# A change to a kernel

A Trainium2 kernel in raw Bass. Each change is traced through the code before it is run; then its result is given, and at the end why.

## The inputs

The reference program's inputs, by name, type and shape:

~~~text
x: float32 [16, 128, 256]
ctx_1024: float32 [16, 128, 256]
L0_xattn_Wq: float32 [256, 256]
L0_xattn_bq: float32 [256]
L0_xattn_Wk: float32 [256, 256]
L0_xattn_bk: float32 [256]
L0_xattn_Wv: float32 [256, 256]
L0_xattn_bv: float32 [256]
L0_xattn_Wo: float32 [256, 256]
L0_xattn_bo: float32 [256]
L0_ffn_q_w: float32 [256, 256]
L0_ffn_k_w: float32 [256, 256]
L0_ffn_v_w: float32 [256, 256]
L0_ffn_out_w: float32 [256, 256]
L0_ffn_gate_w: float32 [256, 256]
L0_ffn_gate_b: float32 [256]
L0_ffn_scale_w: float32 [16, 16]
L0_ffn_n1_g: float32 [256]
L0_ffn_n1_b: float32 [256]
L0_ffn_n2_g: float32 [256]
L0_ffn_n2_b: float32 [256]
L0_ffn_moe_gate_w: float32 [256, 8]
L0_ffn_moe_gate_b: float32 [8]
L0_ffn_w1: float32 [8, 256, 512]
L0_ffn_b1: float32 [8, 512]
L0_ffn_ln_g: float32 [8, 512]
L0_ffn_ln_b: float32 [8, 512]
L0_ffn_w2: float32 [8, 512, 256]
L0_ffn_b2: float32 [8, 256]
L0_ffn_res_scale: float32 [8]
L1_xattn_Wq: float32 [256, 256]
L1_xattn_bq: float32 [256]
L1_xattn_Wk: float32 [256, 256]
L1_xattn_bk: float32 [256]
L1_xattn_Wv: float32 [256, 256]
L1_xattn_bv: float32 [256]
L1_xattn_Wo: float32 [256, 256]
L1_xattn_bo: float32 [256]
L1_ffn_W: float32 [32, 256, 256]
L1_ffn_b: float32 [32, 256]
L1_ffn_ids: int32 [8]
L1_ffn_weights: float32 [8]
~~~

## The kernel

This version passes the check below. Parts that the changes do not touch are left out, as marked.

~~~python
from contextlib import ExitStack
import numpy as np
import concourse.bass as bass
from concourse import mybir
F32 = mybir.dt.float32
BF16 = mybir.dt.bfloat16
I32 = mybir.dt.int32
U32 = mybir.dt.uint32
ALU = mybir.AluOpType
ACT = mybir.ActivationFunctionType
AX = mybir.AxisListType
P = 128
B, D, H, HD = 16, 256, 16, 16
C = D // P
SLOTS = 4
NI = B // SLOTS
G, HG = 4, 4
E, F = 8, 512
FC = F // P
TILES = B * P // P + E - 1
XSLOTS = 4
ADAPTERS, K_ADAPT = 32, 8
VW = 32
# ... lines 24 to 31 stand in the diff
    if isinstance(value, int) and value <= 0:
        return
    eng.wait_ge(sem, value)
class Chain:
    def __init__(self, eng, sem):
        self.eng, self.sem, self.base, self.k, self.turn, self.per = eng, sem, 0, 0, 0, 0
    def start(self, turn, per):
        self.base, self.k, self.turn, self.per = self.base + self.k, 0, turn, per
    def end(self, turns):
        assert self.k == self.per, (self.k, self.per)
        self.base, self.k, self.turn, self.per = self.base + turns * self.per, 0, 0, 0
    def mark(self, ins):
        ins.then_inc(self.sem, 1)
        self.k += 1
    def join_by(self, spare):
        self.join()
# ... lines 48 to 83 stand in the diff
            return None
        turn = i + q // per
        return q % SLOTS, attns[q % per // SLOTS], turn
    def part(q, k):
        if q < 0 or (first and q < 0) or (last and q >= per + SLOTS):
            return []
        slot, turn, names = q % SLOTS, i + q // per, between[q % per // SLOTS][k]
        old = [] if (first and q < SLOTS) else names[0]
        new = [] if (last and q >= per) else names[1]
# ... lines 93 to 118 stand in the diff
    with ctx:
        def sb(name, shape, dt=F32):
            return ctx.enter_context(nc.sbuf_tensor(name, shape, dt))
        def sem(name):
            return ctx.enter_context(nc.semaphore(name))
        ps = ctx.enter_context(nc.psum_tensor("ps", [P, 8, 512], F32))
        bank = [ps[:, n, :] for n in range(8)]
        SC = [bank[0], bank[1]]
        PT = [bank[2], bank[3]]
        M = bank[4:8]
# ... lines 129 to 141 left out
        r_o = sb("r_o", [P, D])
# ... lines 143 to 145 left out
        r_n2 = sb("r_n2", [P, 2, D])
# ... lines 147 to 155 left out
        minus_half = sb("minus_half", [P, 1])
        x_all = sb("x_all", [P, B, D])
# ... lines 158 to 162 left out
        pts = sb("pts", [P, 2, HG * P])
# ... lines 164 to 178 left out
        (xcur, c_in, xn, srcT, qk, vaug, qkT, gate, tmp) = map(list, zip(*[
            carve(arena[u], [D, D, D, 2 * D, 2 * D, H * VW, 2 * D, D, 2 * D]) for u in range(SLOTS)]))
# ... lines 181 to 183 left out
        stats = [sb(f"stats{u}", [P, 6]) for u in range(XSLOTS)]
        mv = [sb(f"mv{u}", [P, 2]) for u in range(XSLOTS)]
        veps = [sb(f"veps{u}", [P, 1]) for u in range(XSLOTS)]
        rstd = [sb(f"rstd{u}", [P, 1]) for u in range(XSLOTS)]
        spare = [sb(f"spare{u}", [P, 1]) for u in range(XSLOTS)]
        rsum = [sb(f"rsum{u}", [P, H]) for u in range(SLOTS)]
        rowscale = [sb(f"rowscale{u}", [P, H]) for u in range(SLOTS)]
        rz = [sb(f"rz{u}", [P, H]) for u in range(SLOTS)]
# ... lines 192 to 228 left out
        x_loaded = [sem(f"x_loaded{u}") for u in range(SLOTS)]
        c_loaded = [sem(f"c_loaded{u}") for u in range(SLOTS)]
# ... lines 231 to 240 left out
        ready = [sem(f"ready{u}") for u in range(SLOTS)]
        full = [sem(f"full{u}") for u in range(SLOTS)]
        var_ready = [sem(f"var_ready{u}") for u in range(SLOTS)]
        rstd_ready = [sem(f"rstd_ready{u}") for u in range(SLOTS)]
        kexp_ready = sem("kexp_ready")
        z_ready = [sem(f"z_ready{u}") for u in range(SLOTS)]
        ez_ready = [sem(f"ez_ready{u}") for u in range(SLOTS)]
        kept = [sem(f"kept{u}") for u in range(SLOTS)]
# ... lines 249 to 251 left out
        turned = sem("turned")
        copied = sem("copied")
        mixed = sem("mixed")
        y_done = [sem(f"y_done{u}") for u in range(SLOTS)]
        y_stored = [sem(f"y_stored{u}") for u in range(SLOTS)]
# ... lines 257 to 265 left out
            for name in ("tile_in", "tile_full", "tile_ready", "tile_var", "tile_rstd", "tile_cols", "tile_out", "tile_stored"))
        dve_own2 = sem("dve_own2")
# ... lines 268 to 281 stand in the diff
                if g == 0:
                    pool.wait_ge(ready[u], product(core))
                    if not (isinstance(n, int) and n < 2):
                        pool.wait_ge(scored, groups(n, G - 1) - 2 * G)
                c, h0 = g // 2, (g % 2) * HG
                keys = qkT[u][:, D + c * P:D + (c + 1) * P]
                pool.tensor_tensor(kexp[:, u % 2, g * HG:(g + 1) * HG, :], keys.unsqueeze(1).broadcast_to([P, HG, P]),
                                   headmask[:, h0:h0 + HG].unsqueeze(2).broadcast_to([P, HG, P]),
                                   ALU.mult).then_inc(kexp_ready, 1)
            def keep(u, dst, src, b, value, saved):
                pool.wait_ge(ready[u], value)
                pool.tensor_copy(dst[:, bass.ds(b, 1), :].rearrange("p a d -> p (a d)"), src).then_inc(kept[u], 1)
            def step(name, core, st):
                if name == "expand":
                    return expand(core, st)
# ... lines 297 to 318 stand in the diff
                                   gate[u]).then_inc(y_stored[u], 16)
            return step
        def core_number(core):
            u, a, i = core
            if a == 2:
                return i * SLOTS + (u + 2 * SLOTS * NI)
            return i * (2 * SLOTS) + (a * SLOTS + u)
        def groups(n, g):
            return n * G + (g + 1)
# ... lines 328 to 330 left out
        def pe_steps(pe):
            def transposes(dst, srcs):
                for n, s in enumerate(srcs):
                    last = pe.transpose(dst[:, n * P:(n + 1) * P], s, ident[:, :])
# ... lines 335 to 337 left out
            def project(dst, xT, w):
                for c in range(C):
                    last = pe.matmul(dst, xT[:, c * P:(c + 1) * P], w[:, c, :], start=(c == 0), stop=(c == C - 1))
                return last
            def core_step(name, core, g):
                u, a, i = core
                n = core_number(core)
                if name == "scores":
                    if g == 0:
                        pe.wait_ge(ready[u], product(core))
                    pe.wait_ge(kexp_ready, groups(n, g))
                    wait(pe, exped, groups(n, g) - 2)
# ... lines 350 to 356 left out
                elif name == "turn":
                    pe.wait_ge(exped, groups(n, g))
                    wait(pe, copied, groups(n, g) - 2)
                    transposes(PT[g % 2], [prob[:, g, j * P:(j + 1) * P] for j in range(HG)]).then_inc(turned, 1)
                elif name == "mix":
                    pe.wait_ge(copied, groups(n, g))
                    for j in range(HG):
                        last = pe.matmul(M[u][VW * j:VW * (j + 1), g * P:(g + 1) * P], vaug[u][:, g * HG + j, :],
                                         pts[:, g % 2, j * P:(j + 1) * P], start=True, stop=True)
                    last.then_inc(mixed, 1)
            def step(name, core, st):
                if core is not None:
                    return core_step(name, core, st)
                u, i = st
                m = M[u]
                def start(k):
# ... lines 373 to 379 stand in the diff
                    pe.wait_ge(c_loaded[u], at(i, 16, 15))
                    transposes(m, halves(c_in[u]) + halves(xn[u])).then_inc(full[u], 1)
                elif name == "a_kv":
                    start(1)
                    project(m, srcT[u][:, 0:D], w_kv).then_inc(full[u], 1)
                elif name == "a_q":
# ... lines 386 to 390 left out
                elif name == "b_o":
                    start(5)
                    transposes(m, halves(ots[u])).then_inc(full[u], 1)
                elif name == "b_oT":
                    start(6)
                    transposes(m, halves(o_tok[u])).then_inc(full[u], 1)
# ... lines 397 to 403 stand in the diff
                    start(9)
                    project(m, srcT[u][:, 0:D], w_qk2).then_inc(full[u], 1)
                elif name == "b_v":
                    start(10)
                    project(m[:, 0:D], srcT[u][:, 0:D], w_v2).then_inc(full[u], 1)
                elif name == "b_qkT":
# ... lines 410 to 423 left out
                elif name == "c_out":
                    start(17)
                    project(m[:, 0:D], oT[u], w_out).then_inc(full[u], 1)
                elif name == "c_x1T":
                    start(18)
                    transposes(m, halves(tmp[u][:, 0:D])).then_inc(full[u], 1)
# ... lines 430 to 436 stand in the diff
                elif name == "d_kv":
                    start3(1)
                    project(m, srcT[u][:, 0:D], w_kv).then_inc(full[u], 1)
                elif name == "d_q":
# ... lines 441 to 445 left out
                elif name == "e_o":
                    start3(5)
                    transposes(m, halves(ots[u])).then_inc(full[u], 1)
                elif name == "e_oT":
                    start3(6)
                    transposes(m, halves(o_tok[u])).then_inc(full[u], 1)
# ... lines 452 to 458 stand in the diff
                    start3(9)
                    project(m[:, 0:D], srcT[u][:, 0:D], w_mix).then_inc(full[u], 1)
            return step
        def act_steps(act):
            def core_step(name, core, g):
                u, a, i = core
                n = core_number(core)
                if name == "scores":
                    act.wait_ge(maxed, groups(n, g))
                    wait(act, turned, groups(n, g) - G)
                    for j in range(HG):
                        h = g * HG + j
                        last = act.activation(prob[:, g, j * P:(j + 1) * P], SC[g % 2][:, j * P:(j + 1) * P], ACT.Exp,
# ... lines 472 to 477 stand in the diff
            def step(name, core, st):
                if core is not None:
                    return core_step(name, core, st)
                u, i = st
                m = M[u]
# ... lines 483 to 495 stand in the diff
                elif name == "b_v":
                    act.wait_ge(full[u], at(i, STEP1 - 2, 9))
# ... lines 498 to 504 stand in the diff
                    copy_out(oT[u], D, 12)
                elif name == "c_gate":
                    act.wait_ge(z_ready[u], at(i, 2, 1))
                    act.activation(tmp[u][:, D:2 * D], tmp[u][:, 0:D], ACT.Exp, scale=-1.0).then_inc(ez_ready[u], 1)
                elif name == "c_gT":
# ... lines 510 to 534 stand in the diff
                own.mark(dve.tensor_scalar(e, e, 1.0, 1.0 / scale, ALU.add, ALU.mult))
                own.join()
                return dve.reciprocal(dst, e)
            def attention_out(u, dst):
                o = heads(M[u], VW)
                own.mark(dve.reciprocal(rsum[u][:, :], o[:, :, HD]))
                own.join()
                dve.tensor_tensor(heads(dst, HD), o[:, :, 0:HD],
                                  rsum[u][:, :].unsqueeze(2).broadcast_to([P, H, HD]), ALU.mult).then_inc(ready[u], 1)
            def core_step(name, core, g):
                u, a, i = core
                n = core_number(core)
                if name == "scores":
                    dve.wait_ge(scored, groups(n, g))
                    hs = slice(g * HG, (g + 1) * HG)
                    own.mark(dve.tensor_reduce(nbias[:, hs], SC[g % 2].rearrange("p (h k) -> p h k", h=HG), AX.X, ALU.max, negate=True))
                    own.join()
                    if a == 1:
# ... lines 553 to 562 stand in the diff
                u, i = st
                m = M[u]
                def taken(k):
# ... lines 566 to 575 stand in the diff
                    own.mark(dve.tensor_tensor(xcur[u], xcur[u], r_o[:, :], ALU.add))
                    own.mark(dve.tensor_tensor(qk[u][:, D:2 * D], m[:, 0:D], r_kv[:, 0:D], ALU.add))
                    dve.tensor_tensor(vaug[u][:, :, 0:HD], heads(m[:, D:2 * D], HD), heads(r_kv[:, D:2 * D], HD), ALU.add).then_inc(ready[u], 1)
                elif name == "a_q":
                    taken(2)
                    dve.tensor_tensor(qk[u][:, 0:D], m[:, 0:D], r_q[:, :], ALU.add).then_inc(ready[u], 1)
# ... lines 582 to 584 left out
                elif name == "b_res":
# ... lines 586 to 589 left out
                    norm_stats(u, xcur[u])
                elif name == "b_norm":
                    normalize(u, xn[u], xcur[u], at(i, LN1, 1)).then_inc(ready[u], 1)
                elif name == "b_scale":
                    dve.wait_ge(ready[u], at(i, STEP1, 10))
                    if not (isinstance(i, int) and i == 0):
# ... lines 596 to 602 stand in the diff
                elif name == "c_o":
                    taken(11)
                    attention_out(u, gate[u])
                elif name == "c_gate":
                    taken(13)
                    dve.tensor_tensor(tmp[u][:, 0:D], m[:, 0:D], r_gate[:, :], ALU.add).then_inc(z_ready[u], 1)
                elif name == "c_gate2":
                    dve.wait_ge(ez_ready[u], at(i, 2, 1))
                    own.mark(sigmoid_of(tmp[u][:, 0:D], tmp[u][:, D:2 * D], 1.0))
                    own.join()
                    dve.tensor_tensor(gate[u], gate[u], tmp[u][:, 0:D], ALU.mult).then_inc(ready[u], 1)
# ... lines 614 to 618 left out
                elif name == "c_norm":
# ... lines 620 to 623 left out
                    dve.tensor_tensor(tmp[u][:, 0:D], tmp[u][:, 0:D], r_n1[:, 1, :], ALU.add).then_inc(ready[u], 1)
                elif name == "c_logits":
                    taken(17)
                    own.mark(dve.tensor_tensor(logits[:, bass.ds(slot_bn(i, u), 1), :].rearrange("p a e -> p (a e)"),
                                               m[:, 0:E], r_route[:, :], ALU.add))
                elif name == "d_moe":
                    b = slot_bn(i, u)
                    row = lambda a: a[:, bass.ds(b, 1), :].rearrange("p a d -> p (a d)")
# ... lines 632 to 654 stand in the diff
                    taken3(2)
                    own.mark(dve.tensor_tensor(qk[u][:, 0:D], m[:, 0:D], r_q[:, :], ALU.add))
                    own.join()
                elif name == "d_rope":
# ... lines 659 to 669 left out
                    dve.tensor_tensor(qk[u], qk[u], tmp[u], ALU.add).then_inc(ready[u], 1)
# ... lines 671 to 673 left out
                elif name == "e_res":
                    taken3(6)
                    own.join()
                    own.mark(dve.tensor_tensor(xcur[u], m[:, 0:D], xcur[u], ALU.add))
# ... lines 678 to 684 stand in the diff
                    own.join()
                    taken3(8)
                    wait(dve, y_stored[u], at(i, 16, -1))
                    dve.tensor_tensor(gate[u], m[:, 0:D], xcur[u], ALU.add).then_inc(y_done[u], 1)
            return step
        W0_ALL = 16 * 16
        with nc.Block() as block:
            @block.sync
            def _(sp):
                def load_rows(u, i):
# ... lines 695 to 699 left out
                    sp.dma_start(xcur[u], t["x"][bass.ds(b, 1), :, :].rearrange("a p d -> p (a d)")).then_inc(x_loaded[u], 16)
                    sp.dma_start(c_in[u], t["ctx"][bass.ds(b, 1), :, :].rearrange("a p d -> p (a d)")).then_inc(c_loaded[u], 16)
# ... lines 702 to 708 left out
                for dst, name in ((w_o, "w_o"), (w_qk2, "w_qk2"), (w_v2, "w_v2"), (w_gate, "w_gate"),
                                  (w_out, "w_out"), (w_route, "w_route")):
                    sp.dma_start(dst[:, :, :], t[name].rearrange("(c p) n -> p c n", p=P)).then_inc(weights0, 16)
                for dst, name, n in ((r_o, "r_o", D), (r_gate, "r_gate", D), (r_scale, "r_scale", D),
                                     (r_route, "r_route", E)):
                    sp.dma_start(dst[:, :], bc_row(name, n)).then_inc(weights0, 16)
                sp.dma_start(r_n1[:, :, :].rearrange("p a d -> p (a d)"), bc_row("r_n1", 2 * D)).then_inc(weights0, 16)
                sp.dma_start(r_n2[:, :, :].rearrange("p a d -> p (a d)"), bc_row("r_n2", 2 * D)).then_inc(weights0, 16)
# ... lines 717 to 731 left out
                sp.wait_ge(turned, 2 * SLOTS * NI * G)
                sp.dma_start(b1_all, bc_row("b1", E * F)).then_inc(rows2, 16)
                sp.dma_start(b2_all, bc_row("b2", E * D)).then_inc(rows2, 16)
                for u in range(2, SLOTS):
                    sp.wait_ge(full[u], NI * (STEP1 - 2))
                    sp.wait_ge(kept[u], 2 * NI)
                for e in range(E):
                    sp.dma_start(w2[:, :, e * D:(e + 1) * D], t["w2"][e].rearrange("(c p) n -> p c n", p=P)).then_inc(down_loaded, 16)
                for dst, name in ((w_kv, "w_kv3"), (w_q, "w_q3"), (w_o, "w_o3")):
                    sp.dma_start(dst[:, :, :], t[name].rearrange("(c p) n -> p c n", p=P)).then_inc(weights3, 16)
                for dst, name, n in ((r_kv, "r_kv3", 2 * D), (r_q, "r_q3", D), (r_o, "r_o3", D)):
                    sp.dma_start(dst[:, :], bc_row(name, n)).then_inc(weights3, 16)
            @block.gpsimd
            def _(pool):
# ... lines 746 to 766 left out
                own.mark(pool.tensor_scalar(iota_j[:, :], iota_i[:, 0:B], float(P), None, ALU.mult))
                own.join()
                for u in range(SLOTS):
                    own.mark(pool.memset(vaug[u], 0.0))
# ... lines 771 to 778 stand in the diff
                    pool.wait_ge(kept[u], 2 * NI)
                for b in range(B):
                    pool.indirect_dma_start(out=sorted_x[:, :], out_offset=bass.IndirectOffsetOnAxis(ap=pos_u[:, b:b + 1], axis=0),
                                            in_=x1_all[:, b, :], in_offset=None).then_inc(scattered, 16)
                pool.wait_ge(scattered, 16 * B)
# ... lines 784 to 796 stand in the diff
            def _(dve):
                dve.memset(top8[:, :, :], 0.0).then_inc(zero_ready, 1)
# ... lines 799 to 805 stand in the diff
                for b in range(B):
# ... lines 807 to 810 left out
                dve.tensor_tensor(small[:, 0, :], top8[:, :, 1], top8[:, :, 0], ALU.subtract).then_inc(z_ready[0], 1)
# ... lines 812 to 816 left out
                dve.wait_ge(ez_ready[0], 2 * NI + 1)
# ... lines 818 to 870 left out
        with nc.Block() as block:
            @block.sync
            def _(sp):
                def turn(i, n):
                    for s in range(n):
                        wait(sp, tile_out[s], i)
                        sp.dma_start(xe[s], sorted_x[bass.ds((i * XSLOTS + s) * P, P), :]).then_inc(tile_in[s], 16)
                run_tiles(sp, turn)
            @block.gpsimd
            def _(pool):
                def turn(i, n):
                    for s in range(n):
                        pool.wait_ge(tile_var[s], i + 1)
                        pool.tensor_tensor(rstd[s][:, :], veps[s][:, :], minus_half[:, :], ALU.pow).then_inc(tile_rstd[s], 1)
                    for s in range(n):
                        pool.wait_ge(tile_out[s], i + 1)
                        pool.dma_start(sorted_y[bass.ds((i * XSLOTS + s) * P, P), :], ye[s]).then_inc(tile_stored[s], 16)
# ... lines 888 to 895 left out
            def _(pe):
                pe.wait_ge(weights2, 16 * (5 + E))
                def turn(i, n):
                    for s in range(n):
                        pe.wait_ge(tile_in[s], at(i, 16, 15))
                        wait(pe, tile_out[s], i)
                        for c in range(C):
                            last = pe.transpose(bank[s][:, c * P:(c + 1) * P], xe[s][:, c * P:(c + 1) * P], ident[:, :])
                        last.then_inc(tile_full[s], 1)
                    for s in range(n):
                        e = pe.value_load(texp_i[0:1, bass.ds(i * XSLOTS + s, 1)], min_val=0, max_val=E - 1)
                        pe.wait_ge(tile_ready[s], at(i, 3, 0))
                        for c in range(C):
                            last = pe.matmul(bank[s], xeT[s][:, c * P:(c + 1) * P], w1[:, c, bass.ds(e * F, F)],
                                             start=(c == 0), stop=(c == C - 1))
                        last.then_inc(tile_full[s], 1)
                    for s in range(n):
                        pe.wait_ge(tile_ready[s], at(i, 3, 1))
                        for c in range(FC):
                            last = pe.transpose(bank[s][:, c * P:(c + 1) * P], hid[s][:, c * P:(c + 1) * P], ident[:, :])
                        last.then_inc(tile_full[s], 1)
                    if isinstance(i, int) and i == 0:
                        pe.wait_ge(down_loaded, 16 * E)
                    for s in range(n):
                        e = pe.value_load(texp_i[0:1, bass.ds(i * XSLOTS + s, 1)], min_val=0, max_val=E - 1)
                        pe.wait_ge(tile_ready[s], at(i, 3, 2))
                        for c in range(FC):
                            last = pe.matmul(bank[s][:, 0:D], hT[s][:, c * P:(c + 1) * P], w2[:, c, bass.ds(e * D, D)],
                                             start=(c == 0), stop=(c == FC - 1))
                        last.then_inc(tile_full[s], 1)
                run_tiles(pe, turn)
            @block.scalar
            def _(act):
                def turn(i, n):
                    for s in range(n):
                        act.wait_ge(tile_full[s], at(i, 4, 0))
                        act.copy(xeT[s], bank[s][:, 0:D]).then_inc(tile_ready[s], 1)
                    for s in range(n):
                        act.wait_ge(tile_full[s], at(i, 4, 2))
                        act.wait_ge(tile_cols[s], i + 1)
                        for c in range(FC):
                            last = act.activation(hT[s][:, c * P:(c + 1) * P], bank[s][:, c * P:(c + 1) * P], ACT.Gelu,
                                                  bias=ecol[s][:, 1, c:c + 1], scale=ecol[s][:, 0, c:c + 1])
                        last.then_inc(tile_ready[s], 1)
                run_tiles(act, turn)
            @block.vector
            def _(dve):
# ... lines 943 to 945 left out
                def turn(i, n):
                    for s in range(n):
                        e = dve.value_load(texp_i[0:1, bass.ds(i * XSLOTS + s, 1)], min_val=0, max_val=E - 1)
                        dve.wait_ge(tile_full[s], at(i, 4, 1))
                        own.mark(dve.tensor_tensor(hid[s], bank[s], b1_all[:, bass.ds(e * F, F)], ALU.add))
                        own.join()
                        own.mark(dve.bn_stats(stats[s][:, :], hid[s]))
                        own.join_by(spare[s][:, :])
                        own.mark(dve.bn_aggr(mv[s][:, :], stats[s][:, :]))
                        own.join()
                        dve.tensor_scalar(veps[s][:, :], mv[s][:, 1:2], EPS, None, ALU.add).then_inc(tile_var[s], 1)
                        own.mark(dve.tensor_copy(ers[s][:, :], rs_row[:, bass.ds(e, 1)]))
                        dve.tensor_copy(ecol[s][:, :, :], gcol[:, :, bass.ds(e, 1), :].rearrange("p a o c -> p a (o c)")).then_inc(tile_cols[s], 1)
                    for s in range(n):
                        dve.wait_ge(tile_rstd[s], i + 1)
                        dve.tensor_scalar(hid[s], hid[s], mv[s][:, 0:1], rstd[s][:, :], ALU.subtract, ALU.mult).then_inc(tile_ready[s], 1)
                    for s in range(n):
                        e = dve.value_load(texp_i[0:1, bass.ds(i * XSLOTS + s, 1)], min_val=0, max_val=E - 1)
                        dve.wait_ge(tile_full[s], at(i, 4, 3))
                        wait(dve, tile_stored[s], at(i, 16, -1))
                        own.mark(dve.tensor_tensor(ye[s], bank[s][:, 0:D], b2_all[:, bass.ds(e * D, D)], ALU.add))
                        own.join()
                        dve.scalar_tensor_tensor(out=ye[s], in0=ye[s], scalar=ers[s][:, 0:1], in1=xe[s],
                                                 op0=ALU.mult, op1=ALU.add).then_inc(tile_out[s], 1)
# ... lines 970 to 975 left out
        with nc.Block() as block:
            @block.sync
            def _(sp):
                def load_context(u, i):
                    if not (isinstance(i, int) and i == 0):
                        sp.wait_ge(ready[u], at(i, STEP3, 1, NI * STEP1 - STEP3))
                    sp.dma_start(c_in[u], t["ctx"][bass.ds(slot_bn(i, u), 1), :, :].rearrange("a p d -> p (a d)")).then_inc(c_loaded[u], 16)
                for u in range(SLOTS):
                    load_context(u, 0)
                for k in range(K_ADAPT):
                    a = sp.value_load(ids_i[0:1, k:k + 1], min_val=0, max_val=ADAPTERS - 1)
                    sp.dma_start(w_adapt[:, k, :].rearrange("p (c n) -> p c n", c=C),
                                 t["w_adapt"][bass.ds(a, 1), :, :].rearrange("o (c p) n -> p (o c) n", p=P)).then_inc(adapters, 16)
                    sp.dma_start(b_adapt[:, k, :], t["b_adapt"][bass.ds(a, 1), :].broadcast_to([P, D])).then_inc(adapters, 16)
# ... lines 990 to 992 left out
                for u in range(SLOTS):
                    sp.wait_ge(y_stored[u], 16 * NI)
            @block.gpsimd
            def _(pool):
                own = Chain(pool, pool_own3)
                for u in range(SLOTS):
                    own.mark(pool.memset(vaug[u], 0.0))
# ... lines 1000 to 1014 stand in the diff
                own = Chain(dve, dve_own3)
                dve.wait_ge(adapters, 2 * 16 * K_ADAPT)
                mix = w_mix[:, :, :].rearrange("p c n -> p (c n)")
                for k in range(K_ADAPT):
# ... lines 1019 to 1024 left out
                    ins = dve.scalar_tensor_tensor(out=mix, in0=w_adapt[:, k, :], scalar=wts[:, k:k + 1], in1=mix,
                                                   op0=ALU.mult, op1=ALU.add)
                    if k == K_ADAPT - 1:
                        ins.then_inc(mix_ready, 1)
                    else:
                        own.mark(ins)
# ... lines 1031 to 1037 stand in the diff
    x = {k: np.asarray(v) for k, v in inputs.items()}
    half = HD // 2
# ... lines 1040 to 1066 left out
~~~

## The check

Each version is built for the chip and then run in the instruction-level simulator with its race detector on. The run must end, and the outputs must be finite and agree with the reference within bounds. A version can fail by a data race, a semaphore race, a deadlock, NaN or inf, wrong values, a read of memory that it has not written, or a refusal by the build. The simulator fills memory that was never written with NaN and refuses most reads of bytes that still belong to an earlier tile.

## Change 1, to the kernel above

~~~diff
--- before.py
+++ after.py
@@ -24,8 +24,8 @@
 EPS = 1e-5
 MASKED = -1e30
 STEP1, STEP3 = 20, 10
-PER_TURN1, PER_TURN3 = 124, 116
-LN1, LN3 = 3, 3
+PER_TURN1, PER_TURN3 = 124, 100
+LN1, LN3 = 3, 2
 def at(i, per, k, base=0):
     return i * per + (base + k + 1)
 def wait(eng, sem, value):
@@ -48,36 +48,44 @@
         self.mark(self.eng.memset(spare, 0.0))
     def join(self):
         self.eng.wait_ge(self.sem, self.turn * self.per + (self.base + self.k))
-def interval(core, following, sides, expand):
-    steps = []
-    if core is not None:
-        steps = [("turn", core, 0), ("scores", core, 2), ("mix", core, 0), ("turn", core, 1), ("scores", core, 3),
-                 ("mix", core, 1), ("turn", core, 2), ("first", following, 0), ("mix", core, 2), ("turn", core, 3),
-                 ("first", following, 1), ("mix", core, 3)]
-    elif following is not None:
-        steps = [("first", following, 0), ("first", following, 1)]
-    steps = [("scores" if n == "first" else n, c, g) for n, c, g in steps if c is not None]
-    side = []
-    for k in range(max(map(len, sides))):
-        side += [x[k] for x in sides if k < len(x)]
-        if k == len(sides[0]) - 1 and expand is not None:
-            side += [("expand", expand, g) for g in range(G)]
-    if core is None:
-        return side + steps
-    out, given = [], 0
-    for n, s in enumerate(steps):
-        out.append(s)
-        upto = min(len(side), (n + 1) * len(side) // len(steps) + 2)
-        out += side[given:upto]
-        given = upto
-    return out
 SIDE_CA = ((["c_o", "c_oT", "c_gate", "c_gate2", "c_gT"], []),
-           (["c_out", "c_norm", "c_x1T", "c_logits"], ["a_norm", "a_norm2"]),
+           (["c_out", "c_norm", "c_x1T", "c_logits"], ["a_stat", "a_norm", "a_T"]),
            ([], ["a_kv", "a_q", "a_qkT"]))
-SIDE_B = (([], ["b_o", "b_oT", "b_res"]), ([], ["b_norm", "b_qk", "b_v"]), ([], ["b_scale", "b_qkT"]))
-SIDE_ED = ((["e_o", "e_oT", "e_res", "e_norm"], []), (["e_ffn"], ["d_moe", "d_norm", "d_norm2"]),
-           ([], ["d_kv", "d_q", "d_rope", "d_qkT"]))
-def turn_steps(i, first, last, attns, between):
+SIDE_B = (([], ["b_o", "b_oT", "b_res"]), ([], ["b_norm", "b_T", "b_qk", "b_v"]), ([], ["b_scale", "b_qkT", "b_scale2"]))
+SIDE_ED = ((["e_o", "e_oT", "e_res", "e_norm"], []), (["e_T", "e_ffn"], ["d_stat", "d_norm", "d_T", "d_kv"]),
+           ([], ["d_q", "d_rope", "d_qkT"]))
+SIDE_D0 = ["d_moe", "d_n2"]
+WINDOWS = ((0.3, 1.0), (0.0, 1.0), (0.0, 0.5), (0.3, 1.0))
+COST = {"scores": 1.07, "turn": 0.43, "mix": 0.32, "a_T": 0.43, "a_kv": 1.71, "a_q": 0.86, "a_qkT": 0.43, "b_o": 0.43,
+        "b_oT": 0.21, "b_res": 0.86, "b_T": 0.21, "b_qk": 1.71, "b_v": 0.86, "b_qkT": 0.43, "c_o": 0.43, "c_oT": 0.21,
+        "c_gate": 0.86, "c_gT": 0.21, "c_out": 0.86, "c_x1T": 0.21, "c_logits": 0.86, "d_T": 0.43, "d_kv": 1.71,
+        "d_q": 0.86, "d_qkT": 0.43, "e_o": 0.43, "e_oT": 0.21, "e_res": 0.86, "e_T": 0.21, "e_ffn": 0.86}
+AFTER = {("pool", "a_stat"): 0.7, ("pool", "b_res"): 0.8, ("pool", "c_out"): 0.8,
+         ("pool", "d_moe"): 1.1, ("pool", "d_n2"): 0.4, ("pool", "d_stat"): 0.7, ("pool", "e_res"): 0.8,
+         ("act", "scores"): 0.9, ("act", "c_gate"): 0.45, ("act", "b_scale"): 0.7, ("pool", "e_ffn"): 0.6}
+def interval(core, before, following, sides):
+    steps = [("turn", core, 0), ("scores", core, 2), ("mix", before, 3), ("turn", core, 1), ("scores", core, 3),
+             ("mix", core, 0), ("turn", core, 2), ("scores", following, 0), ("mix", core, 1), ("turn", core, 3),
+             ("scores", following, 1), ("mix", core, 2)]
+    placed = [((n + 0.5) / len(steps), s) for n, s in enumerate(steps) if s[1] is not None]
+    for names, (start, end) in zip(sides, WINDOWS):
+        placed += [(start + (end - start) * (k + 0.4) / len(names), s) for k, s in enumerate(names)]
+    if following is not None:
+        placed += [(0.5 + 0.1 * g, ("expand", following, g)) for g in range(G)]
+    return [s for _, s in sorted(placed, key=lambda p: p[0])]
+def order_of(engine, steps):
+    if engine == "pe":
+        return steps
+    now, keyed, slot_time = 0.0, [], {}
+    for s in steps:
+        now += COST.get(s[0], 0.0)
+        if s[1] is None:
+            due = slot_time[s[2][0]] = max(now + 0.05, slot_time.get(s[2][0], 0.0))
+        else:
+            due = now + 0.05
+        keyed.append((due + AFTER.get((engine, s[0]), 0.0), s))
+    return [s for _, s in sorted(keyed, key=lambda k: k[0])]
+def turn_steps(i, first, last, attns, between, extra=None):
     per = len(attns) * SLOTS
     def core_of(q):
         if (q < 0 and first) or (q >= per and last):
@@ -93,26 +101,30 @@
         return [(n, None, (slot, turn - 1)) for n in old] + [(n, None, (slot, turn)) for n in new]
     out = []
     for q in range(-3 if first else 0, per + 3 if last else per):
-        sides = [part(q + 3 - k, k) for k in (2, 1, 0)]
-        out += interval(core_of(q), core_of(q + 1) if q >= -1 else None, sides, core_of(q + 1) if q >= -1 else None)
+        sides = [part(q + 3 - k, k) for k in range(3)]
+        if extra and not (last and q + 3 >= per):
+            slot, turn = (q + 3) % SLOTS, i + (q + 3) // per
+            sides.append([(n, None, (slot, turn)) for n in extra])
+        out += interval(core_of(q), core_of(q - 1) if (q > 0 or not first) else None,
+                        core_of(q + 1) if q >= -1 else None, sides)
     return out
 def turn1(i, first, last):
     return turn_steps(i, first, last, (0, 1), (SIDE_CA, SIDE_B))
 def turn3(i, first, last):
-    return turn_steps(i, first, last, (2,), (SIDE_ED,))
-def run_turns(eng, order, step, chain=None, per=0):
+    return turn_steps(i, first, last, (2,), (SIDE_ED,), SIDE_D0)
+def run_turns(eng, name, turn, step, chain=None, per=0):
     for body, turns in ((0, 1), (1, NI - 2), (2, 1)):
         if body == 1:
             with eng.Fori(1, NI - 1) as i:
                 if chain:
                     chain.start(i - 1, per)
-                for s in order(i, False, False):
+                for s in order_of(name, turn(i, False, False)):
                     step(*s)
                 if chain:
                     chain.end(turns)
         else:
             i = 0 if body == 0 else NI - 1
-            for s in order(i, body == 0, body == 2):
+            for s in order_of(name, turn(i, body == 0, body == 2)):
                 step(*s)
 def build(nc, t):
     ctx = ExitStack()
@@ -268,14 +280,20 @@
         dve_own3 = sem("dve_own3")
         pool_own3 = sem("pool_own3")
         mix_ready = sem("mix_ready")
+        normed = [sem(f"normed{u}") for u in range(SLOTS)]
+        shifted = [sem(f"shifted{u}") for u in range(SLOTS)]
+        row_norm = [(mv[u], veps[u], rstd[u], var_ready[u], rstd_ready[u]) for u in range(SLOTS)]
+        block_norm = [(sb(f"mv_b{u}", [P, 2]), sb(f"veps_b{u}", [P, 1]), sb(f"rstd_b{u}", [P, 1]),
+                       sem(f"var_ready_b{u}"), sem(f"rstd_ready_b{u}")) for u in range(SLOTS)]
         def slot_bn(i, u):
             return i * SLOTS + u
         def bc_row(name, n):
             return t[name].rearrange("(a n) -> a n", a=1).broadcast_to([P, n])
-        def pool_steps(pool):
-            def rstd_step(u, n):
-                pool.wait_ge(var_ready[u], n)
-                pool.tensor_tensor(rstd[u][:, :], veps[u][:, :], minus_half[:, :], ALU.pow).then_inc(rstd_ready[u], 1)
+        def pool_steps(pool, own):
+            def rstd_step(u, n, norm=row_norm):
+                mv, veps, rstd, var_ready, rstd_ready = norm[u]
+                pool.wait_ge(var_ready, n)
+                pool.tensor_tensor(rstd[:, :], veps[:, :], minus_half[:, :], ALU.pow).then_inc(rstd_ready, 1)
             def expand(core, g):
                 u, _, _ = core
                 n = core_number(core)
@@ -297,22 +315,31 @@
                 if core is not None:
                     return
                 u, i = st
-                if name == "a_norm":
+                if name == "a_stat":
                     rstd_step(u, at(i, LN1, 0))
                 elif name == "b_res":
                     rstd_step(u, at(i, LN1, 1))
-                elif name == "b_norm":
+                elif name == "b_T":
                     keep(u, x_all, xcur[u], slot_bn(i, u), at(i, STEP1, 8), None)
                 elif name == "c_out":
                     rstd_step(u, at(i, LN1, 2))
-                elif name == "c_norm":
+                elif name == "c_x1T":
                     keep(u, x1_all, tmp[u][:, 0:D], slot_bn(i, u), at(i, STEP1, 18), None)
                 elif name == "d_moe":
+                    rstd_step(u, i + 1, block_norm)
+                elif name == "d_n2":
+                    x = tmp[u][:, 0:D]
+                    pool.wait_ge(normed[u], i + 1)
+                    own.mark(pool.tensor_tensor(x, x, r_n2[:, 0, :], ALU.mult))
+                    own.join()
+                    own.mark(pool.tensor_tensor(x, x, r_n2[:, 1, :], ALU.add))
+                    own.join()
+                    pool.tensor_tensor(x, x, x_all[:, bass.ds(slot_bn(i, u), 1), :].rearrange("p a d -> p (a d)"),
+                                       ALU.add).then_inc(shifted[u], 1)
+                elif name == "d_stat":
                     rstd_step(u, at(i, LN3, 0, NI * LN1))
-                elif name == "d_norm":
+                elif name == "e_res":
                     rstd_step(u, at(i, LN3, 1, NI * LN1))
-                elif name == "e_res":
-                    rstd_step(u, at(i, LN3, 2, NI * LN1))
                 elif name == "e_ffn":
                     pool.wait_ge(y_done[u], i + 1)
                     pool.dma_start(t["out"][bass.ds(slot_bn(i, u), 1), :, :].rearrange("a p d -> p (a d)"),
@@ -373,7 +400,7 @@
                     pe.wait_ge(ready[u], at(i, STEP1, k))
                 def start3(k):
                     pe.wait_ge(ready[u], at(i, STEP3, k, NI * STEP1))
-                if name == "a_norm2":
+                if name == "a_T":
                     if isinstance(i, int) and i == 0 and u == 0:
                         pe.wait_ge(weights0, W0_ALL)
                     start(0)
@@ -397,7 +424,7 @@
                 elif name == "b_res":
                     start(7)
                     project(m[:, 0:D], oT[u], w_o).then_inc(full[u], 1)
-                elif name == "b_norm":
+                elif name == "b_T":
                     start(8)
                     transposes(m, halves(xn[u])).then_inc(full[u], 1)
                 elif name == "b_qk":
@@ -430,7 +457,7 @@
                 elif name == "c_logits":
                     start(19)
                     project(m[:, 0:E], oT[u], w_route).then_inc(full[u], 1)
-                elif name == "d_norm2":
+                elif name == "d_T":
                     start3(0)
                     pe.wait_ge(c_loaded[u], at(i, 16, 15, 16 * NI))
                     transposes(m, halves(c_in[u]) + halves(xn[u])).then_inc(full[u], 1)
@@ -452,7 +479,7 @@
                 elif name == "e_res":
                     start3(7)
                     project(m[:, 0:D], oT[u], w_o).then_inc(full[u], 1)
-                elif name == "e_norm":
+                elif name == "e_T":
                     start3(8)
                     transposes(m, halves(xn[u])).then_inc(full[u], 1)
                 elif name == "e_ffn":
@@ -472,6 +499,10 @@
                                               bias=nbias[:, h:h + 1],
                                               scale=rowscale[u][:, h:h + 1] if a == 1 else float(HD) ** -0.5)
                     last.then_inc(exped, 1)
+                elif name == "turn":
+                    act.wait_ge(turned, groups(n, g))
+                    wait(act, mixed, groups(n, g) - 2)
+                    act.copy(pts[:, g % 2, :], PT[g % 2]).then_inc(copied, 1)
                 elif name == "mix" and g == G - 1:
                     act.wait_ge(mixed, groups(n, g))
                     act.copy(ots[u], M[u]).then_inc(ready[u], 1)
@@ -483,13 +514,13 @@
                 def copy_out(dst, n, k, per=STEP1, base=0):
                     act.wait_ge(full[u], at(i, per - 2 if per == STEP1 else per - 1, k, base))
                     act.copy(dst, m[:, 0:n]).then_inc(ready[u], 1)
-                if name == "a_norm2":
+                if name == "a_T":
                     copy_out(srcT[u], 512, 0)
                 elif name == "a_qkT":
                     copy_out(qkT[u], 512, 3)
                 elif name == "b_oT":
                     copy_out(oT[u], D, 5)
-                elif name == "b_norm":
+                elif name == "b_T":
                     copy_out(srcT[u][:, 0:D], D, 7)
                 elif name == "b_qk":
                     copy_out(qk[u], 512, 8)
@@ -498,7 +529,7 @@
                     act.copy(vaug[u][:, :, 0:HD], m[:, 0:D].rearrange("p (h w) -> p h w", w=HD)).then_inc(ready[u], 1)
                 elif name == "b_scale":
                     act.wait_ge(z_ready[u], at(i, 2, 0))
-                    act.activation(rz[u][:, :], rsum[u][:, :], ACT.Exp, scale=-1.0).then_inc(ez_ready[u], 1)
+                    act.activation(rz[u][:, :], rz[u][:, :], ACT.Exp, scale=-1.0).then_inc(ez_ready[u], 1)
                 elif name == "b_qkT":
                     copy_out(qkT[u], 512, 10)
                 elif name == "c_oT":
@@ -510,25 +541,27 @@
                     copy_out(oT[u], D, 14)
                 elif name == "c_x1T":
                     copy_out(oT[u], D, 16)
-                elif name == "d_norm2":
+                elif name == "d_T":
                     copy_out(srcT[u], 512, 0, STEP3, NI * (STEP1 - 2))
                 elif name == "d_qkT":
                     copy_out(qkT[u], 512, 3, STEP3, NI * (STEP1 - 2))
                 elif name == "e_oT":
                     copy_out(oT[u], D, 5, STEP3, NI * (STEP1 - 2))
-                elif name == "e_norm":
+                elif name == "e_T":
                     copy_out(srcT[u][:, 0:D], D, 7, STEP3, NI * (STEP1 - 2))
             return step
         def dve_steps(dve, own):
-            def norm_stats(u, src):
+            def norm_stats(u, src, norm=row_norm):
+                mv, veps, _, var_ready, _ = norm[u]
                 own.mark(dve.bn_stats(stats[u][:, :], src))
                 own.join_by(spare[u][:, :])
-                own.mark(dve.bn_aggr(mv[u][:, :], stats[u][:, :]))
-                own.join()
-                dve.tensor_scalar(veps[u][:, :], mv[u][:, 1:2], EPS, None, ALU.add).then_inc(var_ready[u], 1)
-            def normalize(u, dst, src, n):
-                dve.wait_ge(rstd_ready[u], n)
-                return dve.tensor_scalar(dst, src, mv[u][:, 0:1], rstd[u][:, :], ALU.subtract, ALU.mult)
+                own.mark(dve.bn_aggr(mv[:, :], stats[u][:, :]))
+                own.join()
+                dve.tensor_scalar(veps[:, :], mv[:, 1:2], EPS, None, ALU.add).then_inc(var_ready, 1)
+            def normalize(u, dst, src, n, norm=row_norm):
+                mv, _, rstd, _, rstd_ready = norm[u]
+                dve.wait_ge(rstd_ready, n)
+                return dve.tensor_scalar(dst, src, mv[:, 0:1], rstd[:, :], ALU.subtract, ALU.mult)
             def heads(x, w):
                 return x.rearrange("p (h w) -> p h w", w=w)
             def sigmoid_of(dst, e, scale):
@@ -553,10 +586,6 @@
                         dve.tensor_tensor(nbias[:, hs], nbias[:, hs], rowscale[u][:, hs], ALU.mult).then_inc(maxed, 1)
                     else:
                         dve.tensor_scalar(nbias[:, hs], nbias[:, hs], float(HD) ** -0.5, None, ALU.mult).then_inc(maxed, 1)
-                elif name == "turn":
-                    dve.wait_ge(turned, groups(n, g))
-                    wait(dve, mixed, groups(n, g) - 2)
-                    dve.tensor_copy(pts[:, g % 2, :], PT[g % 2]).then_inc(copied, 1)
             def step(name, core, st):
                 if core is not None:
                     return core_step(name, core, st)
@@ -566,10 +595,10 @@
                     dve.wait_ge(full[u], at(i, STEP1 - 2, k))
                 def taken3(k):
                     dve.wait_ge(full[u], at(i, STEP3 - 1, k, NI * (STEP1 - 2)))
-                if name == "a_norm":
+                if name == "a_stat":
                     dve.wait_ge(x_loaded[u], at(i, 16, 15))
                     norm_stats(u, xcur[u])
-                elif name == "a_norm2":
+                elif name == "a_norm":
                     normalize(u, xn[u], xcur[u], at(i, LN1, 0)).then_inc(ready[u], 1)
                 elif name == "a_kv":
                     taken(1)
@@ -596,7 +625,8 @@
                         dve.wait_ge(kept[u], at(i, 2, 1, -2))
                     own.mark(dve.tensor_tensor(tmp[u][:, 0:D], qk[u][:, 0:D], r_scale[:, :], ALU.mult))
                     own.join()
-                    dve.tensor_reduce(rsum[u][:, :], heads(tmp[u][:, 0:D], HD), AX.X, ALU.add).then_inc(z_ready[u], 1)
+                    dve.tensor_reduce(rz[u][:, :], heads(tmp[u][:, 0:D], HD), AX.X, ALU.add).then_inc(z_ready[u], 1)
+                elif name == "b_scale2":
                     dve.wait_ge(ez_ready[u], at(i, 2, 0))
                     own.mark(sigmoid_of(rowscale[u][:, :], rz[u][:, :], 2.0 * float(HD) ** -0.5))
                     own.join()
@@ -632,23 +662,17 @@
                     own.mark(dve.scalar_tensor_tensor(out=tmp[u][:, 0:D], in0=row(g_all), scalar=wsum[:, bass.ds(b, 1)],
                                                       in1=row(x1_all), op0=ALU.mult, op1=ALU.add))
                     own.join()
+                    norm_stats(u, tmp[u][:, 0:D], block_norm)
+                elif name == "d_n2":
+                    normalize(u, tmp[u][:, 0:D], tmp[u][:, 0:D], i + 1, block_norm).then_inc(normed[u], 1)
+                elif name == "d_stat":
+                    dve.wait_ge(shifted[u], i + 1)
                     norm_stats(u, tmp[u][:, 0:D])
                 elif name == "d_norm":
-                    b = slot_bn(i, u)
-                    own.mark(normalize(u, tmp[u][:, 0:D], tmp[u][:, 0:D], at(i, LN3, 0, NI * LN1)))
-                    own.join()
-                    own.mark(dve.tensor_tensor(tmp[u][:, 0:D], tmp[u][:, 0:D], r_n2[:, 0, :], ALU.mult))
-                    own.join()
-                    own.mark(dve.tensor_tensor(tmp[u][:, 0:D], tmp[u][:, 0:D], r_n2[:, 1, :], ALU.add))
-                    own.join()
-                    own.mark(dve.tensor_tensor(xcur[u], tmp[u][:, 0:D], x_all[:, bass.ds(b, 1), :].rearrange("p a d -> p (a d)"), ALU.add))
-                    own.join()
-                    norm_stats(u, xcur[u])
-                elif name == "d_norm2":
-                    normalize(u, xn[u], xcur[u], at(i, LN3, 1, NI * LN1)).then_inc(ready[u], 1)
+                    normalize(u, xn[u], tmp[u][:, 0:D], at(i, LN3, 0, NI * LN1)).then_inc(ready[u], 1)
                 elif name == "d_kv":
                     taken3(1)
-                    own.mark(dve.tensor_tensor(xcur[u], xcur[u], r_o[:, :], ALU.add))
+                    own.mark(dve.tensor_tensor(xcur[u], tmp[u][:, 0:D], r_o[:, :], ALU.add))
                     own.mark(dve.tensor_tensor(qk[u][:, D:2 * D], m[:, 0:D], r_kv[:, 0:D], ALU.add))
                     dve.tensor_tensor(vaug[u][:, :, 0:HD], heads(m[:, D:2 * D], HD), heads(r_kv[:, D:2 * D], HD), ALU.add).then_inc(ready[u], 1)
                 elif name == "d_q":
@@ -678,7 +702,7 @@
                     own.join()
                     norm_stats(u, xcur[u])
                 elif name == "e_norm":
-                    normalize(u, xn[u], xcur[u], at(i, LN3, 2, NI * LN1)).then_inc(ready[u], 1)
+                    normalize(u, xn[u], xcur[u], at(i, LN3, 1, NI * LN1)).then_inc(ready[u], 1)
                 elif name == "e_ffn":
                     dve.wait_ge(ready[u], at(i, STEP3, 8, NI * STEP1))
                     own.mark(dve.tensor_tensor(xcur[u], xcur[u], r_mix[:, :], ALU.add))
@@ -771,8 +795,7 @@
                 own.join()
                 for u in range(SLOTS):
                     pool.memset(vaug[u][:, :, HD:HD + 1], 1.0).then_inc(consts, 1)
-                steps = pool_steps(pool)
-                run_turns(pool, turn1, steps)
+                run_turns(pool, "pool", turn1, pool_steps(pool, own), own, 0)
                 pool.wait_ge(route_c, 1)
                 pool.wait_ge(zeroed, 16 * TILES)
                 for u in range(SLOTS):
@@ -784,13 +807,13 @@
             @block.tensor
             def _(pe):
                 pe.wait_ge(consts, SLOTS)
-                run_turns(pe, turn1, pe_steps(pe))
+                run_turns(pe, "pe", turn1, pe_steps(pe))
                 pe.wait_ge(route_a, 1)
                 pe.matmul(bank[0][:, 0:P], before_me[:, :], onehot[:, :, :].rearrange("p b e -> p (b e)"), start=True, stop=True).then_inc(route_b, 1)
                 pe.matmul(bank[1][:, 0:P], ones[:, :], onehot[:, :, :].rearrange("p b e -> p (b e)"), start=True, stop=True).then_inc(route_b, 1)
             @block.scalar
             def _(act):
-                run_turns(act, turn1, act_steps(act))
+                run_turns(act, "act", turn1, act_steps(act))
                 act.wait_ge(z_ready[0], 2 * NI + 1)
                 act.activation(small[:, 1, :], small[:, 0, :], ACT.Exp).then_inc(ez_ready[0], 1)
             @block.vector
@@ -799,7 +822,7 @@
                 dve.wait_ge(weights0, W0_ALL)
                 dve.wait_ge(consts, SLOTS)
                 own = Chain(dve, dve_own)
-                run_turns(dve, turn1, dve_steps(dve, own), own, PER_TURN1)
+                run_turns(dve, "dve", turn1, dve_steps(dve, own), own, PER_TURN1)
                 dve.wait_ge(zeroed, 16 * TILES)
                 own.join()
                 own.mark(dve.tensor_scalar(ids_f[:, :], ids_i[:, :], 0.0, None, ALU.add))
@@ -1000,15 +1023,16 @@
                 own.join()
                 for u in range(SLOTS):
                     pool.memset(vaug[u][:, :, HD:HD + 1], 1.0).then_inc(consts, 1)
-                run_turns(pool, turn3, pool_steps(pool))
+                own.join()
+                run_turns(pool, "pool", turn3, pool_steps(pool, own), own, 2 * SLOTS)
             @block.tensor
             def _(pe):
                 pe.wait_ge(weights3, 16 * 6)
                 pe.wait_ge(mix_ready, 1)
-                run_turns(pe, turn3, pe_steps(pe))
+                run_turns(pe, "pe", turn3, pe_steps(pe))
             @block.scalar
             def _(act):
-                run_turns(act, turn3, act_steps(act))
+                run_turns(act, "act", turn3, act_steps(act))
             @block.vector
             def _(dve):
                 dve.wait_ge(weights3, 16 * 6)
@@ -1031,7 +1055,7 @@
                     own.mark(dve.scalar_tensor_tensor(out=r_mix[:, :], in0=b_adapt[:, k, :], scalar=wts[:, k:k + 1], in1=r_mix[:, :],
                                                       op0=ALU.mult, op1=ALU.add))
                 own.join()
-                run_turns(dve, turn3, dve_steps(dve, own), own, PER_TURN3)
+                run_turns(dve, "dve", turn3, dve_steps(dve, own), own, PER_TURN3)
 def kernel(**inputs):
     import concourse.bacc as bacc
     from concourse.bass_utils import run_bass_kernel_spmd
~~~

### Trace

1. Hunks in order.
- Constants: `PER_TURN3` 116→100, `LN3` 3→2.
- `interval` is rewritten with `WINDOWS`; `("mix", before, 3)` moves one interval later; `order_of` re-sorts per engine; steps are renamed or split; `SIDE_D0` is new.
- `turn_steps` adds `extra` for slot `(q + 3) % SLOTS`; `run_turns` takes a name.
- New semaphores `normed`, `shifted`; `block_norm` buffers and semaphores.
- Pool: `d_n2` works on `tmp[u][:, 0:D]`; `keep` moves to `b_T`, `c_x1T`; rstd counts change.
- PE: renames.
- ACT: gains the `turn` copy `PT`→`pts`; `b_scale` runs in place on `rz`.
- DVE: `norm` argument; loses `turn`; `b_scale2` split off; `d_*` rewritten on `tmp`.
- Launch lines: pool `Chain` with per 0 and `2 * SLOTS`.

2. Chain counts. DVE phase 3 per slot loses four marks of old `d_norm`; `norm_stats` still runs three times (`d_moe`, `d_stat`, `e_res`). 116 − 4·4 = 100, which agrees. Pool `d_n2` marks twice per slot: 8 = `2 * SLOTS`. A middle turn has q = 0..3, four extras. Pool phase 1 has no `d_n2`, so k = 0 = per. The asserts hold.

3. Extras. First turn: q = −3..3 gives q+3 = 0..6: turn 0 slots 0–3, turn 1 slots 0–2. Last turn i = 3: only q = 0 fails `q + 3 >= per` and so gets extras, slot 3, turn 3. All 16 rows are covered. `normed`, `shifted`, `var_ready_b` wait at i + 1, one increment per turn. Row norm: `d_stat` at 2i+13, `e_res` at 2i+14, continuing from 12 = `NI * LN1`. Consistent.

4. Placement, phase 3. `part(r, k)` runs in interval r − 3 + k. Slot u at turn t has r = 4t+u. Interval r−3: k=0 old names `e_o…e_norm` (turn t−1) at 0.37, 0.545, 0.72, 0.895, and extras `d_moe` at 0.44, `d_n2` at 0.79. Interval r−2: `e_T`, `e_ffn`, `d_stat`, `d_norm`, `d_T`, `d_kv`. Interval r−1: `d_q` 0.067, `d_rope` 0.233, `d_qkT` 0.4, expand from 0.5, scores of core r at 0.625.

5. Does the late `mix 3` meet `e_o`? Core r−4 runs in interval r−4; its `mix 3` sits at 0.208 of interval r−3, before `e_o` at 0.37. ACT's `act.copy(ots[u], M[u])` follows `mixed`, and PE `start3(5)` waits on it. In the last turn q runs to 6; q = 4 has `before = core_of(3)`, valid, so the last mix is issued. PE order of scores is core q groups 2, 3, then q+1 groups 0, 1; mixes are (q−1, 3), (q, 0..2). Counters stay in group order.

6. ACT `turn` copy. It waits `turned >= groups(n,g)` and `mixed >= groups − 2`. For (core, 0) that is mix (before, 2), issued in the previous interval; for (core, 1) mix (before, 3), issued just ahead. PE `turn` waits `copied >= groups − 2`. With `("act","scores"): 0.9`, can ACT scores (core, 2) fall behind a copy that needs it? Copy (core, 2) is placed at 0.54; between lie turn 1 (0.43), scores 3 (1.07) and mix 0, more than 0.9. Scores (following, 0) precede turn (q+1, 0) by mix, turn, scores: over 0.9. Scores (following, 1) at 0.875 precede turn 1 of the next interval by mix 0.32, turn 0.43, scores 1.07. Scores (core, 3) to turn 3: over 0.9. PE scores waits `exped >= groups − 2`, met by ACT steps that need DVE's `maxed` and earlier PE work. No cycle here. ACT reading PSUM and writing SBUF is legal.

7. DVE lost `wait(turned)` and `wait(mixed)`. What did they also order? DVE `scores` writes `nbias[:, hs]` for (n, g), which ACT read for (n−1, g). DVE waits `scored` (n, g); PE waited `exped >= groups − 2`, covering (n−1, g), four back. Closed by `wait(pe, exped, groups(n, g) - 2)`.

8. `tmp` at `d_moe` (turn t). Previous users: `d_rope` of t−1 on DVE, ending with `.then_inc(ready[u], 1)`, reading `tmp[u]`. The head of `d_moe` lies partly in lines left out. By interval r−3 DVE has waited `scored` for core r−4, which PE issued after `ready[u] >= product(core)`, a count beyond `d_rope`. Closed. Pool `d_n2` waits `normed`, joins between its own three operations, and DVE `d_stat` waits `shifted`. Pool operands are all SBUF. `x_all`, `r_n2` come from the first block.

9. `d_kv` now writes `xcur[u]` from `tmp`. Previous reader: `e_ffn` of t−1, whose last instruction increments `y_done`, not the chain. Between come `d_stat` and `d_norm`; is the write ordered after that read? `d_stat`'s `bn_stats` is marked and joined, later on the same in-order DVE queue; the old code wrote `xcur` behind similar joins. `d_kv` also waits `taken3(1)`. The Trainium skill ("PSUM — Partial Sum Buffer") states the VectorE queue is strict FIFO; a write after a read several joined instructions later is ordered. Then `d_rope` writes `tmp` after `d_q`'s `own.join()`, which covers `d_kv`'s mark. Closed.

10. `stats[u]` and `spare[u]` are shared by both norms. In interval r−3, `d_moe` and `e_res` use them in sequence on DVE; each `norm_stats` joins after `bn_aggr`. `mv_b`, `veps_b`, `rstd_b` are separate, so `e_norm` keeps its own `mv`. Pool writes `rstd_b` at t after `var_ready_b`, which DVE raises after `d_n2` of t−1. Closed.

11. Pool ordering. Delays: `d_moe` 1.1, `e_res` 0.8, `d_n2` 0.4. Can pool wait on `normed` ahead of a step DVE needs first? DVE order for the slot: `d_moe`, `e_res`, `d_n2`, `e_norm`. `d_moe` at 0.44 to `d_n2` at 0.79 spans mix 0.32, turn 0.43, `e_oT` 0.21, scores 1.07, so pool's `d_moe` precedes its `d_n2` in full intervals. In interval −3 of the first turn no core exists: only `d_moe`, `d_n2` for slot 0, with no cost between them. `now` = 0 for both; due = 0.05. Keys: pool `d_moe` 1.15, pool `d_n2` 0.45.

12. Follow that. Interval −3: `core_of(-3)` is None, `following` is None, `part(0, 0)` gives old = [] and new = [], parts with q < 0 are empty. With an empty `names` the comprehension never divides. So the list is `d_moe`, `d_n2` for (0, 0), neither in `COST`. Pool's sort puts `d_n2` (0.45) before `d_moe` (1.15). Pool first executes `pool.wait_ge(normed[0], 1)`. `normed[0]` is raised by DVE `d_n2`, whose `normalize` waits `rstd_ready_b0 >= 1`. That is raised only by pool's `rstd_step(u, i + 1, block_norm)` in `d_moe`, queued behind the wait. `slot_time` is taken before `AFTER` is added, so it does not preserve slot order. The cycle is closed on every schedule.

13. Phase 1 comes earlier. `rz` is written by DVE `b_scale`, read in place after `z_ready`, consumed after `ez_ready`. Startup intervals: pool `a_stat` for slot 0 is keyed 0.75; DVE `a_norm` waits on it, and expand for core 0 comes after `a_kv` (1.71). `keep` at `b_T` has no delay while `b_res` has 0.8, but they lie an interval apart with scores between. At the tail, pool `c_out` is keyed +0.8 and `c_x1T` waits `ready` 18. In interval 10 of the last turn, slot 3 k=1 runs `c_out`, `c_norm`, `c_x1T` with no core and no other side: `c_out` due T+0.8, `c_x1T` due T+0.21. Pool then waits `ready[3]` at 18 from `c_norm`, whose normalise needs pool's `c_out` rstd; the body of `c_norm` is left out, though `LN1` index 2 has no other consumer. That is a likely earlier cycle of the same kind.

14. Weighing. No race was found on the printed lines ahead of these points. The cycle of step 12 is certain from printed lines; step 13 may hang earlier, with the same class. The forecast is a deadlock.

Verdict before the run: it deadlocks (chance of passing: 2 in 100).

### Result

The version deadlocked.

~~~text
DeadlockException: Deadlock detected!
simulate(): machine quiescent with 33 timeline(s) still parked — deadlock:
  core 0 I-170: parked on SemWait { wait: SyncWait { sync_type: semaphore, id: 125, ant_name: Some("full3"), wait_mode: sem_ge_imm, wait_value: Some(72), wait_reg: None }, receive_overhead_ns: 0 }
  core 0 I-3090: parked on SemWait { wait: SyncWait { sync_type: semaphore, id: 121, ant_name: Some("ready3"), wait_mode: sem_ge_imm, wait_value: Some(79), wait_reg: None }, receive_overhead_ns: 29 }
  core 0 I-4510: parked on SemWait { wait: SyncWait { sync_type: semaphore, id: 125, ant_name: Some("full3"), wait_mode: sem_ge_imm, wait_value: Some(71), wait_reg: None }, receive_overhead_ns: 8 }
  core 0 I-6150: parked on SemWait { wait: SyncWait { sync_type: semaphore, id: 133, ant_name: Some("rstd_ready3"), wait_mode: sem_ge_imm, wait_value: Some(12), wait_reg: None }, receive_overhead_ns: 7 }
[cut]
~~~

## Trying a fix

Step 13 found it: vector awaits `rstd_ready3` 12, `c_norm`; `ready3` 79 is `c_x1T`; scalar's `full3` 71 and sync's 72 follow. The message is cut. Adding `AFTER` inside each slot's running maximum orders this pair and step 12's `d_moe`, `d_n2`, which one constant would not.

~~~diff
--- before.py
+++ after.py
@@ -80,9 +80,8 @@
     for s in steps:
         now += COST.get(s[0], 0.0)
+        due = now + 0.05 + AFTER.get((engine, s[0]), 0.0)
         if s[1] is None:
-            due = slot_time[s[2][0]] = max(now + 0.05, slot_time.get(s[2][0], 0.0))
-        else:
-            due = now + 0.05
-        keyed.append((due + AFTER.get((engine, s[0]), 0.0), s))
+            due = slot_time[s[2][0]] = max(due, slot_time.get(s[2][0], 0.0))
+        keyed.append((due, s))
     return [s for _, s in sorted(keyed, key=lambda k: k[0])]
 def turn_steps(i, first, last, attns, between, extra=None):
~~~

A slot's later side step can no longer get a smaller key than its earlier side step, and the stable sort keeps ties in list order. `c_out` then precedes `c_x1T`, and `d_moe` precedes `d_n2`. No count or buffer changes. Pushed steps could block other slots, but the startup and tail orders traced show no cycle. The third block has not been seen running, so a hidden race there is the main risk. Chance of passing: 83 in 100.

The patched version passed the check.

The pass confirms that keys which cannot fall among a slot's side steps clear the reported cycle. It does not test separately that the `d_moe`, `d_n2` half was needed, and the patched version was not run on a chip. "vector awaits" is likely: `c_norm`'s body is left out and the message names no engine. The patch cures the fault. In full intervals it leaves Pool's `d_n2` where it was: the 0.43 of `d_T` lies between it and the same slot's `e_res`, so `d_n2` was already keyed 0.03 above `e_res` (0.43 + 0.4 against 0.8).

## Why change 1 failed

The rule comes from the code: Pool meets its waits in the order `order_of` emits, and a delay added after the running maximum can exceed the cost between two steps of a slot. The earlier kernel kept list order on each engine, so `c_out` preceded `keep`.

A chip would hang too (not run): the Trainium skill, "Debugging Trainium Hangs", names unsatisfiable semaphore waits as a cause of hangs.

The trace in hindsight. Step 13 found the reported cycle, but step 14 rested the forecast on step 12's cycle, which the failing run never reached.

Step 13 is false in "interval 10 of the last turn": `part(11, 1)` runs at q = 11 − 3 + 1 = 9. It leaned on the left-out body of `c_norm`; the wait on `rstd_ready3` at 12 bears out that reading.

Step 8 is false in "The head of `d_moe` lies partly in lines left out": the listing prints it up to `row = lambda ...`, and the diff goes on from line 632 with the write to `tmp[u][:, 0:D]`, with no wait before it.

Step 12's inversion (0.45 before 1.15) recounts correctly. In the patched version both keys are 1.15 and the stable sort keeps `d_moe` first. The failing run stopped before phase 3, so only the patched version's pass bears on the race checks of steps 8 to 10; it reported no race.

To carry over. When a change re-sorts each engine's steps by estimated time plus a per-step delay, compute the keys in the first and last intervals, where few costed steps separate two steps of one slot. Check that no engine's wait lands ahead of its own step that the wait depends on.
